# A change to a kernel

A Trainium2 kernel in raw Bass. Each change is traced through the code before it is run; then its result is given, and at the end why.

## The inputs

The reference program's inputs, by name, type and shape:

~~~text
L0_attn_x: float32 [4, 1024, 128]
L0_attn_slope_rate: float32 [8, 1, 1]
L0_attn_qkvu_w: float32 [512, 128]
L0_attn_qkvu_b: float32 [512]
L0_attn_out_w: float32 [128, 128]
L0_attn_out_b: float32 [128]
L0_attn_theta: float32 [8, 1, 16]
L0_ffn_wqkv: float32 [2, 128, 1536]
L0_ffn_q_scale: float32 [2, 64]
L0_ffn_k_scale: float32 [2, 64]
L0_ffn_wo: float32 [2, 512, 128]
L0_ffn_ln_g: float32 [2, 128]
L0_ffn_ln_b: float32 [2, 128]
L0_ffn_w1: float32 [2, 128, 682]
L0_ffn_b1: float32 [2, 682]
L0_ffn_w2: float32 [2, 341, 128]
L0_ffn_b2: float32 [2, 128]
L1_attn_wave_w: float32 [16, 128]
L1_attn_wave_b: float32 [16]
L1_attn_kernel_w: float32 [512, 128]
L1_attn_kernel_b: float32 [512]
L1_attn_out_w: float32 [128, 128]
L1_ffn_gate_w: float32 [128, 8]
L1_ffn_gate_b: float32 [8]
L1_ffn_w1: float32 [8, 128, 128]
L1_ffn_b1: float32 [8, 128]
L1_ffn_w2: float32 [8, 128, 128]
L1_ffn_b2: float32 [8, 128]
L1_ffn_w3: float32 [8, 128, 128]
L1_ffn_b3: float32 [8, 128]
~~~

## The kernel

This version passes the check below. Parts that the changes do not touch are left out, as marked.

~~~python
import math
from contextlib import ExitStack
import concourse.bass as bass
from concourse import mybir
F32 = mybir.dt.float32
BF16 = mybir.dt.bfloat16
I32 = mybir.dt.int32
U32 = mybir.dt.uint32
ALU = mybir.AluOpType
ACT = mybir.ActivationFunctionType
AXX = mybir.AxisListType.X
P = 128
B, N, D = 4, 1024, 128
T = N // P
BLK = 512
J = N // BLK
TB = BLK // P
LN_EPS = 1e-5
H, HD = 8, 16
G = 2
RMS_EPS = 1e-6
TWO_PI_HI, TWO_PI_MID, TWO_PI_LO = 6.28125, 0.0019350051879882812, 3.0199159819e-07
PI_IN = 3.1415925
ROUND = 12582912.0
LAYERS, HB, DH, WIN = 2, 8, 64, 64
INNER = HB * DH
PAIRS = HB // 2
HID = int(D * 4 * 2 / 3)
FB = -(-HID // P)
FW = [min(P, HID - P * i) for i in range(FB)]
HALF = P // 2
MASKED = -1e30
S, KS = 33, 64
CW = 2 * H + H * S
SC = 3
NCH = S // SC
CHUNKS = T * NCH
BCH = TB * NCH
GB = 5
LAG = 2
AHEAD_CHUNKS = 9
HALF_TABLE = 2 * NCH - 1
E_ = 8
EARLY = B - 1
def ap3(tensor_ap, dims):
    return bass.AP(tensor=tensor_ap.tensor, offset=tensor_ap.offset, ap=[tensor_ap.ap[0]] + [list(d) for d in dims])
def plan(steps):
    where, nxt, turns = {}, {}, {}
    for part_, b, what, *a in steps:
        for key, pool in KEYS[part_][what](*a):
            i = nxt.get(pool, 0)
            bank = pool[i % len(pool)]
            nxt[pool] = i + 1
            where[(b, *key)] = (bank, turns.get(bank, 0))
            turns[bank] = turns.get(bank, 0) + 1
    return where, turns
PROJ, SCORE, TURN, CB = ("pa", "pb"), ("sc",), ("ta", "tb"), ("c0", "c1")
PERIOD = 29.0
OPENING, LATE_OPENING, TAIL_AT = 7.0, 4.0, 22.0
SECOND_LAYER = 9.0
AT = {
# ... lines 62 to 65 left out
DENSE = (0.5, 0.59, 0.8)
HEAD_AT, GATHER_AT, GATHER_END = 20.8, 22.8, 44.0
NEXT_AT, NEXT_GATHER, NEXT_END = 17.3, 18.98, 20.78
SUM_LAG = 0.4
NORMS = (0, 1, 2, 3, 4, 6, 5, 7)
def norm_steps(m):
    return [("mean", m), ("var", m)]
def feed_forward_steps(l, j):
    return norm_steps(2 + 2 * l + j) + [("ff", l, j, f) for f in range(FB)] + [("down", l, j)]
def opening_steps():
    steps = [("zero",), ("xT",)] + [("kq", i) for i in range(2 * J * G)] + [("vu",), ("kt",), ("u",), ("KV",), ("E", 0), ("E", 1), ("heads", 0), ("E", 2), ("heads", 1)]
    steps += [("square", 0), ("E", 3), ("heads", 2), ("rms", 0), ("heads", 3), ("y", 0), ("square", 1), ("ao", 0), ("rms", 1), ("mean", 0), ("y", 1), ("var", 0), ("ao", 1)]
    return steps + [("mean", 1), ("shift", 0, 0), ("var", 1), ("shift", 0, 1)]
# ... lines 79 to 81 left out
    for i, step in enumerate(opening):
# ... lines 83 to 88 left out
        for what, phase in at.items():
# ... lines 90 to 106 left out
    for i, step in enumerate(steps[:HEAD]):
        out.append((NEXT_AT + (NEXT_GATHER - NEXT_AT) * i / HEAD, step))
    for i, step in enumerate(late):
# ... lines 110 to 119 left out
def schedule(e):
    out = []
    for b in range(B):
        out += [(PERIOD * b + time, ("first", b, *step)) for time, step in first_times(e)]
        out += [(PERIOD * b + time, ("second", b, *step)) for time, step in second_times() if b < B - 1 or time < TAIL_AT]
    return [step for _, step in sorted(out, key=lambda x: x[0])] + tail_steps()
def when(what, *a):
    if what == "w":
        return NCH * (a[0] - 1) + NCH // 2
    return BCH * (a[0] + 1) - 1 if what in ("cT", "co") else a[0]
def second_head(j):
    return [("x2t", j)] + [("wk", t) for t in range(TB * j, TB * (j + 1))] + [("pos", j)]
# ... lines 132 to 138 left out
        if n >= LAG:
            steps.append(("acc", n - LAG))
            if (n - LAG + 1) % BCH == 0:
                j = (n - LAG) // BCH
                steps += [("cT", j), ("co", j)]
        if n == HALF_TABLE - GB:
            steps += second_head(1)
    return steps
HEAD = 2 + TB + 1
CLEAR = 12
QE = E_ * EARLY * J
QL = QE + E_
QA = QL + E_
def expert_part(q):
    if q < QE:
        e, k = divmod(q, EARLY * J)
        return e, k // J, k % J
    return (q - QE) % E_, EARLY, (q - QE) // E_
def gating_steps(m):
    return [("x3T", m, j) for j in range(J)] + [("lg", m, j) for j in range(J)] + [("soft", m), ("rank", m), ("iT", m)]
def moe_steps(q0, q1, stages):
    out = []
    for q in range(q0, q1 + len(stages) - 1):
        for lag, what in enumerate(stages):
            if q0 <= q - lag < q1:
                out.append((what, q - lag))
    return out
def merge(main, side):
    out, done = [], 0
    for i, step in enumerate(main):
        out.append(step)
        while done < len(side) and (done + 1) * len(main) <= (i + 1) * len(side):
            out.append(side[done])
            done += 1
    return out + side[done:]
def tail_steps():
    late = second_head(1)
    done = {step for time, step in second_times() if time < TAIL_AT}
    second = [("second", B - 1, *x) for x in late + [x for x in second_steps() if x not in late] if x not in done]
    beside = [s for m in range(EARLY) for s in gating_steps(m)] + moe_steps(0, QE, ("h1", "h2", "y", "vs"))
    beside += [("x3T", EARLY, 0), ("lg", EARLY, 0)] + moe_steps(QE, QL, ("h1", "h2", "y"))
    last = moe_steps(QL, QA, ("h1", "h2", "y"))
    behind = [("x3T", EARLY, 1), ("lg", EARLY, 1)] + last[:3] + [("soft", EARLY), ("rank", EARLY)] + last[3:]
    behind += [("vs", q) for q in range(QE, QA)] + [("iT", EARLY)]
    h = len([x for x in late if x not in done])
    k = len(second) - CLEAR
    return second[:h] + merge(second[h:k], [("moe", B, *x) for x in beside]) + second[k:] + [("moe", B, *x) for x in behind]
FIRST_KEYS = {
    "xT": lambda: [(("xT", j), PROJ) for j in range(J)],
    "kq": lambda i: [(("kq", i), PROJ)],
    "zero": lambda: [],
    "vu": lambda: [(("vu", j), PROJ) for j in range(J)],
    "u": lambda: [(("u", j), PROJ) for j in range(J)],
# ... lines 192 to 214 left out
SECOND_KEYS = {
# ... lines 216 to 219 left out
    "co": lambda j: [(("co", j), ("c1",))],
}
MOE_BANKS = ("pa", "pb", "ta", "tb")
FINAL = ("c0", "c1", "pa", "pb", "ta", "tb", "c0", "c1")
MOE_KEYS = {
    "soft": lambda m: [(("pT", m), MOE_BANKS)],
    "rank": lambda m: [],
    "iT": lambda m: [(("iT", m, j), MOE_BANKS) for j in range(J)],
    **{k: (lambda k: lambda *i: [((k, *i), MOE_BANKS)])(k) for k in ("x3T", "lg", "h1", "h2", "y")},
    "vs": lambda q: [],
}
KEYS = {"first": FIRST_KEYS, "second": SECOND_KEYS, "moe": MOE_KEYS}
def build(nc, A):
    where, turns = plan(schedule("pe"))
    with ExitStack() as ctx:
        def sb(name, shape, dt=F32):
            return ctx.enter_context(nc.sbuf_tensor(name, shape, dt))
        psum = {n: ctx.enter_context(nc.psum_tensor(n, [P, BLK], F32)) for n in ("pa", "pb", "ta", "tb", "c0", "c1")}
        psum["sc"] = ctx.enter_context(nc.psum_tensor("sc", [P, 2, BLK], F32))
# ... lines 239 to 269 left out
        def col(i, rows=P):
            return cols[0:rows, i:i + 1]
# ... lines 272 to 279 left out
        keyT = sb("keyT", [P, 2, 2, PAIRS, HALF])
# ... lines 281 to 283 left out
        SIZE_A, SIZE_C = 11264, 9632
# ... lines 285 to 287 left out
        def part(which, *shape):
            n = 1
            for s in shape:
                n *= s
            at = used[which]
            used[which] = at + n
            v = (pool_c if which == "c" else pool_a)[:, at:at + n]
            if len(shape) == 1:
                return v
            names = " ".join(f"d{i}" for i in range(len(shape)))
            return v.rearrange(f"p ({names}) -> p {names}", **{f"d{i}": s for i, s in enumerate(shape)})
# ... lines 299 to 305 left out
        KV = part("a", T, D)
# ... lines 307 to 316 left out
        PT = part("b", 2, PAIRS, 2, P)
# ... lines 318 to 343 left out
        x3 = x2tok
# ... lines 345 to 347 left out
        prT, wt = (gates[:, k].rearrange("p m (t e) -> p m t e", t=T) for k in (2, 3))
        fin = pool_c[:, 0:B * N].rearrange("p (t d) -> p t d", d=D)
# ... lines 350 to 352 left out
        frs, fnb, ftmp = few[:, 8:10, :], few[:, 10, :], few[:, 11, :]
        x3T = pool_a[:, 5 * N:9 * N].rearrange("p (m n) -> p m n", m=B)
# ... lines 355 to 360 left out
        vm = vmix.rearrange("p a h d -> p (a h d)")
        def ys(q):
            if QE <= q < QL:
                return ys8[:, q - QE, :]
            return csy[:, (q - QL) % 4, :] if q >= QL + 4 else ys4[:, (q - QL if q >= QL else q) % 4, :]
        def indT(m, at, n):
            return (vm[0:E_] if m == EARLY else wq[0:E_, N * m:N * (m + 1)])[:, at:at + n]
        mw = rot.rearrange("p l t a w c -> p l (t a w c)").rearrange("p l (e i d) -> p (l e) i d", i=4, d=D)
        rk1 = lnc[:, 0, :].rearrange("p (t e f) -> p t e f", t=T, e=E_)
        rk2 = lnc[:, 1, :].rearrange("p (t e f) -> p t e f", t=T, e=E_)
        def lgS(m):
            return (x1, xb)[m % 2][0:E_, 1:1 + N]
        vacc = sb("vacc", [P, E_])
        v8 = sb("v8", [E_, D])
        assert max(used["a"], used["b"]) <= SIZE_A and used["c"] <= SIZE_C, used
        posr = pool_c[:, 0:N]
        ang = pool_c[:, N:3 * N].rearrange("p (g n) -> p g n", g=G)
        kk = pool_c[:, 3 * N:5 * N].rearrange("p (g n) -> p g n", g=G)
        rbase = pool_c[:, 5 * N:7 * N].rearrange("p (t c) -> p t c", t=T)
        qkscale = pool_c[:, 7 * N:7 * N + 512].rearrange("p (l c) -> p l c", l=LAYERS)
        tri = pool_c[:, 8 * N:8 * N + P]
        table = nc.dram_tensor("rows_of_x2", (N + 1, 2 * D), F32, kind="Internal").ap()
        x3_dram = nc.dram_tensor("x3_of_all", (B * N, D), F32, kind="Internal").ap()
        PER = {
            "x_loaded": 16, "a_rot": 8, "a_scan": 16, "a_state": 2, "a_zero": 1, "a_att": 1, "a_square": 2, "a_rstd": 2, "a_y": 3,
            "a_ln_square": 2, "a_ln_rstd": 2, "a_ln_out": 2, "ln_square": 6, "ln_rstd": 6, "ln_out": 6,
            "b_shift": 8, "b_square": 32, "b_ss": 32, "b_rn": 32, "b_cos": 16, "b_sin": 32, "b_qk": 16,
            "b_max": 16, "b_recip": 16, "b_mix0": 256, "b_mix1": 256, "b_newton": 48, "c_newton": 8, "f_shift": 9, "f_edge": 1, "f_hn": 4, "f_res": 2,
            "c_silu": 2, "c_act": 4, "c_pos": 26, "c_w": T, "c_table0": 48, "c_table1": 48, "c_prod": CHUNKS, "c_acc": CHUNKS - J,
            **{f"c_gather{i}": 16 * SC * -(-(CHUNKS - i) // GB) for i in range(GB)},
            "c_z": 2, "c_bn": 16, "c_rstd": 4, "c_x3": 8, "c_saved0": 16, "c_saved1": 16,
        }
        SEM = {n: ctx.enter_context(nc.semaphore(n)) for n in PER}
        MOE = {n: ctx.enter_context(nc.semaphore(f"d_{n}")) for n in ("x3", "max", "exp", "rank", "relu", "experts", "sum")}
        filled = {n: ctx.enter_context(nc.semaphore(f"{n}_filled")) for n in psum}
        drained = {n: ctx.enter_context(nc.semaphore(f"{n}_drained")) for n in psum}
        loaded0 = ctx.enter_context(nc.semaphore("first_weights_loaded"))
        loaded = ctx.enter_context(nc.semaphore("weights_loaded"))
        setup = {n: ctx.enter_context(nc.semaphore(f"setup_{n}")) for n in ("dve", "act", "pool", "ready")}
        last = {n: ctx.enter_context(nc.semaphore(f"final_{n}")) for n in ("filled", "vacc", "turned", "v8", "bn", "rstd", "newton", "out_a", "out_v", "stored")}
        def reach(eng, sem, value):
            if not isinstance(value, int) or value > 0:
                eng.wait_ge(sem, value)
                if not isinstance(value, int) and eng in (nc.gpsimd, nc.sync):
                    apart(eng)
        def apart(eng):
            eng.nop(nofuse=True)
        def norm(name, m):
            return ("a_" if m < 2 else "") + "ln_" + name, NORMS.index(m) - (0 if m < 2 else 2)
        def wait_norm(eng, name, m, b):
            sem, n = norm(name, m)
            wait(eng, sem, b, n + 1)
        def wait(eng, name, b, n):
            reach(eng, SEM[name], b * PER[name] + n)
        def wait_filled(eng, key, b):
            if b < 0:
                return
            bank, n = where[(b, *key)]
            reach(eng, filled[bank], n + 1)
            return psum[bank]
        def wait_drained(eng, key, b):
            if b >= 0:
                bank, n = where[(b, *key)]
                reach(eng, drained[bank], n + 1)
        def wait_free(eng, key, b):
            bank, n = where[(b, *key)]
            reach(eng, drained[bank], n)
            return psum[bank]
        def full(key, b):
            return filled[where[(b, *key)][0]]
        def empty(key, b):
            return drained[where[(b, *key)][0]]
        def moe_filled(eng, *key):
            return wait_filled(eng, key, B)
        def moe_drained(eng, *key):
            wait_drained(eng, key, B)
        def moe_free(eng, *key):
            return wait_free(eng, key, B)
        def moe_full(*key):
            return full(key, B)
        def moe_empty(*key):
            return empty(key, B)
        def run(eng, first, second, moe, order="pe"):
            for part_, b, *s in schedule(order):
                if part_ == "first":
                    first(b, *s)
                elif part_ == "second":
                    second(b, *s)
                else:
                    moe(*s)
        def chunk_added(eng, b, n):
            if n % BCH == BCH - 1:
                wait_filled(eng, ("sum", n // BCH), b)
            else:
                wait(eng, "c_acc", b, n + 1 - n // BCH)
        def attention_half(eng, b, j):
            if j:
                return wait_filled(eng, ("att",), b)[:, j, :]
            wait(eng, "a_att", b, 1)
            return psum["sc"][:, 0, :]
        def gel(l, j, f):
            return (lnc, lnq)[f % 2][:, (2 + 2 * l + j) % 2, :]
# ... lines 463 to 465 left out
        def at_start(b):
            return isinstance(b, int) and b == 0
        block = ctx.enter_context(nc.Block())
        @block.sync
        def _(sp):
            sp.wait_ge(setup["ready"], 1)
            def first(b, what, *a):
                if what == "xT" and not at_start(b):
                    wait(sp, "a_y", b - 1, 3)
                    sp.dma_start(xtok[:], A["batch"](A["x"], b)).then_inc(SEM["x_loaded"], 16)
                elif what == "v":
                    l, n = a
                    wait_drained(sp, ("vp", l, n), b)
                    i = T * l + n
                    for rows, at in ((slice(0, HALF), i % 3), (slice(HALF, P), (i + 1) % 3)):
                        sp.dma_start(vmix[rows, at], vring[rows, n % 2]).then_inc(SEM[f"b_mix{n % 2}"], 16)
            def second(b, what, *a):
                if what == "x2t":
                    j, = a
                    wait_drained(sp, ("x2t", j), b)
                    wait(sp, "c_prod", b, 0)
                    landed, half = SEM[f"c_table{j}"], x2tok[:, TB * j:TB * (j + 1), :]
                    rows = table[:, D:2 * D]
                    sp.dma_start(table[1 + BLK * j:1 + BLK * (j + 1), 0:D].rearrange("(t p) d -> p t d", p=P), half).then_inc(landed, 16)
                    sp.dma_start(rows[BLK * j:BLK * (j + 1)].rearrange("(t p) d -> p t d", p=P), half).then_inc(landed, 16)
                    if j == 0:
                        sp.dma_start(table[0:1, 0:D], x2tok[0:1, 0, :]).then_inc(landed, 16)
                    else:
                        sp.dma_start(rows[N:N + 1], x2tok[P - 1:P, T - 1, :]).then_inc(landed, 16)
                elif what == "co":
                    j, = a
                    wait(sp, "c_x3", b, TB * (j + 1))
                    sp.dma_start(A["batch"](A["flat"](x3_dram), b)[:, TB * j:TB * (j + 1), :], x3[:, TB * j:TB * (j + 1), :]).then_inc(SEM[f"c_saved{j}"], 16)
            def load_x3(m):
                for j in range(J):
                    sp.wait_ge(SEM[f"c_saved{j}"], 16 * (m + 1))
                if m:
                    moe_filled(sp, "x3T", m - 1, J - 1)
                else:
                    wait(sp, "a_y", B - 1, 3)
                sp.dma_start(xtok[:], A["batch"](x3_dram, m)).then_inc(MOE["x3"], 16)
            def moe(what, *a):
                if what == "x3T" and a == (0, 0):
                    load_x3(0)
                    wait(sp, "b_qk", B - 1, LAYERS * T)
                    for e in range(E_):
                        sp.dma_start(mw[:, e, 0:3, :], A["experts"][e]).then_inc(MOE["experts"], 16)
                        sp.dma_start(mw[:, e, 3, :], A["everywhere"](A["b3"], D * e, D)).then_inc(MOE["experts"], 16)
                elif what == "x3T" and a[1] == J - 1 and a[0] + 1 < EARLY:
                    load_x3(a[0] + 1)
            for dst, src in weight_loads[:n_first]:
                sp.dma_start(dst, src).then_inc(loaded0, 16)
            sp.dma_start(xtok[:], A["batch"](A["x"], 0)).then_inc(SEM["x_loaded"], 16)
            for dst, src in weight_loads[n_first:]:
                sp.dma_start(dst, src).then_inc(loaded, 16)
            run(sp, first, second, moe)
            for i in range(B * J):
                sp.wait_ge(last["out_v" if i % 2 else "out_a"], TB * (i // 2 + 1))
                sp.dma_start(A["outv"](i), fin[:, TB * i:TB * (i + 1), :]).then_inc(last["stored"], 16)
            for j in range(J):
                sp.wait_ge(SEM[f"c_saved{j}"], 16 * B)
            sp.wait_ge(last["stored"], 16 * B * J)
        @block.gpsimd
        def _(pool):
            pool.sem_inc(setup["ready"], 1)
            nc.gpsimd.memset(x1[:, 0:1], 0.0)
            nc.gpsimd.memset(xb[:, 0:1], 0.0)
            nc.gpsimd.memset(xm[:, 0:1], 0.0)
            nc.gpsimd.memset(keyT[:], 0.0)
            nc.gpsimd.memset(none[:], 0.0)
            nc.gpsimd.memset(vmix[:], 0.0)
            nc.gpsimd.memset(vacc[:], 0.0)
            nc.gpsimd.memset(meanw[:], 1.0 / D).then_inc(setup["pool"], 1)
            pool.wait_ge(setup["pool"], 1)
            def first(b, what, *a):
                if what == "zero":
                    wait_filled(pool, ("O", LAYERS - 1, T - 1), b - 1)
                    nc.gpsimd.memset(vp[:], 0.0).then_inc(SEM["a_zero"], 1)
            def gather(b, n):
                if n == 0:
                    wait(pool, "c_table0", b, 48)
                if n % BCH == 0:
                    wait(pool, "c_pos", b, 13 * (n // BCH + 1))
                if n == HALF_TABLE:
                    wait(pool, "c_table1", b, 48)
                if n >= GB:
                    chunk_added(pool, b, n - GB)
                else:
                    chunk_added(pool, b - 1, CHUNKS - 1 - (CHUNKS - 1 - n) % GB)
                t, c = divmod(n, NCH)
                for s in range(SC):
                    pool.indirect_dma_start(
                        gat[:, n % GB, s, :], None, table,
                        bass.IndirectOffsetOnAxis(ap=idx[:, t, SC * c + s:SC * c + s + 1], axis=0),
                    ).then_inc(SEM[f"c_gather{n % GB}"], 16)
            def second(b, what, *a):
                if what == "pos" and a[0] == 0:
                    for n in range(GB - 1):
                        gather(b, n)
                elif what == "w":
                    t, = a
                    wait(pool, "c_pos", b, 13 * (t // TB + 1))
                    wait(pool, "c_prod", b - (t < 2), NCH * (t - 1 + (T if t < 2 else 0)))
                    for c in range(2):
                        ins = nc.gpsimd.tensor_tensor(
                            wlh[:, t % 2, :, c, :], ap3(wk[:, t, 2 * H:], [[1, S], [S, H]]),
                            ap3(frac[:, S * t:, c], [[2, S], [0, H]]), ALU.mult)
                    ins.then_inc(SEM["c_w"], 1)
                elif what == "g":
                    n = a[0] + GB - 1
                    if n < CHUNKS:
                        gather(b, n)
            def moe(what, *a):
                pass
            run(pool, first, second, moe)
        @block.scalar
        def _(act):
            act.wait_ge(setup["ready"], 1)
            act.wait_ge(loaded0, 16 * n_first)
            def angles():
                act.wait_ge(setup["dve"], 8)
                for g in range(G):
                    nc.scalar.activation(csT[:, g, :], ang[:, g, :], ACT.Sin).then_inc(setup["act"], 1)
            def decays():
                act.wait_ge(loaded, 16 * n_loads)
                for h in range(H):
                    nc.scalar.activation(emask[:, h % 4, h // 4, :], tri, ACT.Exp, scale=slope[:, h:h + 1])
                nc.scalar.activation(es[:], slope_c[:], ACT.Exp).then_inc(setup["act"], 1)
            def log_exp():
                nc.scalar.preload_act_table_set("natural_log_exp_and_others")
            def copy_out(key, dst, b, view=None):
                src = wait_filled(act, key, b)
                nc.scalar.copy(dst, src[:, :] if view is None else view(src)).then_inc(empty(key, b), 1)
            def tiles(n):
                return lambda s: s[:, :].rearrange("p (a b) -> p a b", a=n)
# ... lines 601 to 723 left out
            def moe(what, *a):
# ... lines 725 to 728 left out
                elif what == "lg":
                    m, j = a
                    src = moe_filled(act, "lg", m, j)
                    if j == 0 and m >= 2:
                        moe_filled(act, "pT", m - 2)
                    nc.scalar.activation(lgS(m)[:, BLK * j:BLK * (j + 1)], src[0:E_, :], ACT.Identity, bias=gb[:]).then_inc(moe_empty("lg", m, j), 1)
                elif what == "soft":
                    m, = a
                    act.wait_ge(MOE["max"], 3 * m + 1)
                    nc.scalar.activation(lgS(m), lgS(m), ACT.Exp, bias=lgs[:, m, 0:1], accum_out=lgs[:, m, 1:2]).then_inc(MOE["exp"], 1)
                elif what == "iT":
                    m, = a
                    for j in range(J):
                        src = moe_filled(act, "iT", m, j)
                        nc.scalar.copy(indT(m, BLK * j, BLK), src[0:E_, :]).then_inc(moe_empty("iT", m, j), 1)
                elif what == "h1":
                    q, = a
                    src = moe_filled(act, "h1", q)
                    nc.scalar.activation(h1s[:, q % 2, :], src[:, :], ACT.Relu, bias=col(C1 + expert_part(q)[0])).then_inc(moe_empty("h1", q), 1)
                elif what == "h2":
                    q, = a
                    src = moe_filled(act, "h2", q)
                    nc.scalar.activation(h2s[:, q % 2, :], src[:, :], ACT.Relu, bias=col(C2 + expert_part(q)[0])).then_inc(moe_empty("h2", q), 1)
                elif what == "y":
                    q, = a
                    moe_drained(act, "y", q)
                    nc.scalar.activation(ys(q), ys(q), ACT.Relu).then_inc(MOE["relu"], 1)
            def token_rstd(sem, stats, logs, at):
                ts = slice(at, at + TB)
                stats()
                nc.scalar.activation(rst[:, 0, ts], mv[:, ts, 1], ACT.Ln, bias=col(EPS)).then_inc(sem, 1)
                logs()
                nc.scalar.activation(rst[:, 1, ts], rst[:, 0, ts], ACT.Exp, scale=-0.5).then_inc(sem, 1)
            run(act, first, second, moe, "act")
            for g in range(B):
                ts = slice(T * g, T * (g + 1))
                act.wait_ge(last["bn"], 2 * T * (g + 1))
                nc.scalar.activation(frs[:, 0, ts], fmv[:, ts, 1], ACT.Ln, bias=col(EPS)).then_inc(last["rstd"], 1)
                act.wait_ge(last["rstd"], 2 * g + 1)
                nc.scalar.activation(frs[:, 1, ts], frs[:, 0, ts], ACT.Exp, scale=-0.5).then_inc(last["rstd"], 1)
                act.wait_ge(last["newton"], 5 * (g + 1))
                for t in range(TB):
                    i = T * g + t
                    nc.scalar.activation(fin[:, i, :], psum[FINAL[2 * g]][:, P * t:P * (t + 1)], ACT.Identity, bias=fnb[:, i:i + 1],
                                         scale=frs[:, 1, i:i + 1]).then_inc(last["out_a"], 1)
        @block.vector
        def _(dve):
            V = nc.vector
            dve.wait_ge(setup["ready"], 1)
            dve.wait_ge(loaded0, 16 * n_first)
            for g in range(G):
                V.tensor_scalar(ang[:, g, :], posr, col(TH + g), None, ALU.mult)
            V.tensor_copy(identb[:], ident[:]).then_inc(setup["dve"], 1)
# ... lines 782 to 790 left out
            dve.wait_ge(setup["dve"], 7)
            V.tensor_scalar(ang[:, :, :], ang[:, :, :], -PI_IN, None, ALU.max).then_inc(setup["dve"], 1)
            def shift(dst, src, j, sem):
                V.tensor_copy(dst[0:64], src[0:64, 1 + BLK * j:1 + BLK * (j + 1)]).then_inc(SEM[sem], 1)
                V.tensor_copy(dst[64:P], src[64:P, BLK * j:BLK * (j + 1)]).then_inc(SEM[sem], 1)
            def block_of(x, j):
                return x[:, 1 + BLK * j:1 + BLK * (j + 1)]
            def polish(r, x, t, sem, done):
                V.scalar_tensor_tensor(t, x, -0.5, r, ALU.mult, ALU.mult).then_inc(sem, 1)
                done(1)
                V.tensor_tensor(t, t, r, ALU.mult).then_inc(sem, 1)
                done(2)
                V.scalar_tensor_tensor(r, t, 1.5, r, ALU.add, ALU.mult).then_inc(sem, 1)
                done(3)
# ... lines 805 to 966 left out
            def normalize(b, l, t):
                i = T * l + t
                wait(dve, "b_rn", b, 2 * i + 2)
                polish(ssq[:, t % 2, 1, :], ssq[:, t % 2, 0, :], newt[:, 0:16], SEM["b_newton"], lambda k: wait(dve, "b_newton", b, 3 * i + k))
                for w, key in enumerate((("qp", l, t), ("kp", l, t))):
                    src = wait_filled(dve, key, b)
                    V.tensor_tensor(qn[:, w], src[:, :].rearrange("p (h d) -> p h d", h=HB),
                                    ap3(ssq[:, t % 2, 1, HB * w:HB * (w + 1)], [[1, HB], [0, DH]]), ALU.mult).then_inc(empty(key, b), 1)
# ... lines 975 to 988 left out
            def token_polish(at, sem, done):
                ts = slice(at, at + TB)
                V.tensor_scalar(rst[:, 0, ts], mv[:, ts, 1], LN_EPS, None, ALU.add).then_inc(sem, 1)
                done(1)
                polish(rst[:, 1, ts], rst[:, 0, ts], newt[:, 0:TB], sem, lambda k: done(1 + k))
            def second(b, what, *a):
# ... lines 995 to 1010 left out
                elif what == "co":
# ... lines 1012 to 1024 left out
                    for t in range(TB * j, TB * (j + 1)):
                        V.tensor_scalar(x3[:, t, :], zc[:, t % TB, :], mv[:, t, 0:1], rst[:, 1, t:t + 1], ALU.subtract, ALU.mult).then_inc(SEM["c_x3"], 1)
            def moe(what, *a):
                if what == "soft":
                    m, = a
                    moe_drained(dve, "lg", m, J - 1)
                    V.tensor_reduce(lgs[:, m, 0:1], lgS(m), AXX, ALU.max, negate=True).then_inc(MOE["max"], 1)
                    dve.wait_ge(MOE["exp"], m + 1)
                    V.reciprocal(lgs[:, m, 2:3], lgs[:, m, 1:2]).then_inc(MOE["max"], 1)
                    dve.wait_ge(MOE["max"], 3 * m + 2)
                    V.tensor_scalar(lgS(m), lgS(m), lgs[:, m, 2:3], None, ALU.mult).then_inc(MOE["max"], 1)
                    src = moe_filled(dve, "pT", m)
                    V.tensor_copy(prT[:, m], src[:, 0:T * E_].rearrange("p (t e) -> p t e", t=T)).then_inc(moe_empty("pT", m), 1)
                elif what == "rank":
                    ranks(*a)
                elif what == "y":
                    q, = a
                    src = moe_filled(dve, "y", q)
                    V.tensor_tensor(ys(q).rearrange("p (t c) -> p t c", t=TB), src[:, :].rearrange("p (t c) -> p t c", t=TB),
                                    ap3(mw[:, expert_part(q)[0], 3, :], [[0, TB], [1, D]]), ALU.add).then_inc(moe_empty("y", q), 1)
            def positions(b, j):
                ts = slice(TB * j, TB * (j + 1))
                p4, l4, f4 = pos[:, ts], lo[:, ts], frac.rearrange("p (t s) c -> p t s c", t=T)[:, ts]
                wait(dve, "c_act", b, 2 * (j + 1))
                wait(dve, "c_w", b - 1, TB * (j + 1))
                def step(i, ins):
                    ins.then_inc(SEM["c_pos"], 1)
                    wait(dve, "c_pos", b, 13 * j + i)
                def spread(k):
                    return ap3(fp[:, k, ts], [[1, TB], [0, S]])
                step(1, V.tensor_reduce(fp[:, 0, ts], sgt[:, 0, ts], AXX, ALU.add))
                step(2, V.tensor_reduce(fp[:, 1, ts], sgt[:, 1, ts], AXX, ALU.add))
                step(3, V.tensor_scalar(fp[:, 2, ts], fp[:, 0, ts], 15.0 / H, 1.0, ALU.mult, ALU.add))
                step(4, V.scalar_tensor_tensor(fp[:, 3, ts], fp[:, 1, ts], 16.0 / H, base[:, ts], ALU.mult, ALU.add))
                step(5, V.tensor_tensor(p4, ap3(sidx[:], [[0, TB], [1, S]]), spread(2), ALU.mult))
                step(6, V.tensor_tensor(p4, p4, spread(3), ALU.add))
                step(7, V.tensor_scalar(p4, p4, 0.0, N - 1.0, ALU.max, ALU.min))
                step(8, V.tensor_scalar(l4, p4, ROUND, ROUND, ALU.add, ALU.subtract))
                step(9, V.tensor_tensor(f4[:, :, :, 0], l4, p4, ALU.is_gt))
                step(10, V.tensor_tensor(l4, l4, f4[:, :, :, 0], ALU.subtract))
                step(11, V.tensor_tensor(f4[:, :, :, 1], p4, l4, ALU.subtract))
                step(12, V.tensor_scalar(f4[:, :, :, 0], f4[:, :, :, 1], -1.0, 1.0, ALU.mult, ALU.add))
                wait(dve, f"c_gather{(BCH * (j + 1) - 1) % GB}", b - 1, 16 * SC * ((BCH * (j + 1) - 1) // GB + 1))
                V.tensor_scalar(idx[:, ts], l4, 1.0, None, ALU.add).then_inc(SEM["c_pos"], 1)
            def ranks(m):
                other = ap3(prT[:, m], [[E_, T], [0, E_], [1, E_]])
                own = ap3(prT[:, m], [[E_, T], [1, E_], [0, E_]])
                moe_drained(dve, "pT", m)
                def step(i, ins):
                    ins.then_inc(MOE["rank"], 1)
                    dve.wait_ge(MOE["rank"], 7 * m + i)
                step(1, V.tensor_tensor(rk1, other, own, ALU.is_gt))
                step(2, V.tensor_tensor(rk2, other, own, ALU.is_equal))
                step(3, V.tensor_tensor(rk2, rk2, ap3(ties[:], [[0, T], [E_, E_], [1, E_]]), ALU.mult))
                step(4, V.tensor_tensor(rk1, rk1, rk2, ALU.add))
                step(5, V.tensor_reduce(cnt[:, m], rk1.rearrange("p t e f -> p (t e) f"), AXX, ALU.add))
                step(6, V.tensor_scalar(ind[:, m], cnt[:, m], 1.5, None, ALU.is_lt))
                V.tensor_tensor(wt[:, m], ind[:, m].rearrange("p (t e) -> p t e", t=T), prT[:, m], ALU.mult).then_inc(MOE["rank"], 1)
            run(dve, first, second, moe, "dve")
            dve.wait_ge(MOE["sum"], 1)
            V.tensor_copy(vacc[:], psum["sc"][:, 0, 0:E_]).then_inc(last["vacc"], 1)
            dve.wait_ge(last["turned"], 1)
            V.tensor_copy(v8[:], psum["sc"][0:E_, 1, 0:D]).then_inc(last["v8"], 1)
            def final_bank(i):
                return psum[FINAL[i // TB]][:, P * (i % TB):P * (i % TB + 1)]
            def final_stats(g):
                dve.wait_ge(last["filled"], g + 1)
                for i in range(T * g, T * (g + 1)):
                    V.bn_stats(fbn[:, i, :], final_bank(i)).then_inc(last["bn"], 1)
                dve.wait_ge(last["bn"], 2 * T * g + T)
                for i in range(T * g, T * (g + 1)):
                    V.bn_aggr(fmv[:, i, :], fbn[:, i, :]).then_inc(last["bn"], 1)
            def final_norm(g):
                ts = slice(T * g, T * (g + 1))
                dve.wait_ge(last["rstd"], 2 * g + 2)
                V.tensor_scalar(frs[:, 0, ts], fmv[:, ts, 1], LN_EPS, None, ALU.add).then_inc(last["newton"], 1)
                dve.wait_ge(last["newton"], 5 * g + 1)
                polish(frs[:, 1, ts], frs[:, 0, ts], ftmp[:, ts], last["newton"], lambda k: dve.wait_ge(last["newton"], 5 * g + 1 + k))
                V.scalar_tensor_tensor(fnb[:, ts], fmv[:, ts, 0], -1.0, frs[:, 1, ts], ALU.mult, ALU.mult).then_inc(last["newton"], 1)
                for i in range(T * g + TB, T * (g + 1)):
                    V.tensor_scalar(fin[:, i, :], final_bank(i), fmv[:, i, 0:1], frs[:, 1, i:i + 1], ALU.subtract, ALU.mult).then_inc(last["out_v"], 1)
            for g in range(B):
                final_stats(g)
                if g:
                    final_norm(g - 1)
            final_norm(B - 1)
        @block.tensor
        def _(pe):
            pe.wait_ge(setup["ready"], 1)
# ... lines 1114 to 1116 left out
            PE = nc.tensor
            mm = PE.matmul
            def turn_tiles(out, src, n=TB):
                for i in range(n):
                    ins = PE.transpose(out[:, P * i:P * (i + 1)], src(i), ident[:])
                return ins
            def first(b, what, *a):
# ... lines 1124 to 1128 left out
                elif what == "kq":
# ... lines 1130 to 1134 left out
                    out = wait_free(pe, ("kq", i), b)
                    mm(out[:, :], wkq[:, w, P * g:P * (g + 1)], xin[:, BLK * j:BLK * (j + 1)], start=True, stop=True).then_inc(full(("kq", i), b), 1)
                elif what == "vu":
                    if at_start(b):
# ... lines 1139 to 1294 left out
            def block_of(x, j):
                return x[:, 1 + BLK * j:1 + BLK * (j + 1)]
# ... lines 1297 to 1341 left out
            def moe(what, *a):
# ... lines 1343 to 1349 left out
                    turn_tiles(out, lambda i: (xtok if m < EARLY else x3)[:, TB * j + i, :]).then_inc(moe_full("x3T", m, j), 1)
                elif what == "lg":
# ... lines 1352 to 1354 left out
                    out = moe_free(pe, "lg", m, j)
                    mm(out[0:E_, :], gw[:], x3T[:, m, BLK * j:BLK * (j + 1)], start=True, stop=True).then_inc(moe_full("lg", m, j), 1)
                elif what == "soft":
                    m, = a
                    pe.wait_ge(MOE["max"], 3 * m + 3)
                    out = moe_free(pe, "pT", m)
                    apart(pe)
# ... lines 1362 to 1364 left out
                elif what == "iT":
                    m, = a
                    pe.wait_ge(MOE["rank"], 7 * (m + 1))
                    for j in range(J):
                        out = moe_free(pe, "iT", m, j)
                        for i in range(TB):
                            t = TB * j + i
                            ins = PE.transpose(out[0:E_, P * i:P * (i + 1)], ind[:, m, E_ * t:E_ * (t + 1)], ident[:])
                        ins.then_inc(moe_full("iT", m, j), 1)
                elif what in ("h1", "h2", "y", "vs"):
                    expert(what, *a)
            def expert(what, q):
                e, m, j = expert_part(q)
                if what == "h1":
                    if q == 0:
                        pe.wait_ge(MOE["experts"], 32 * E_)
                elif what == "h2":
                    moe_drained(pe, "h1", q)
# ... lines 1383 to 1385 left out
                    apart(pe)
                else:
                    if q == 0:
                        pe.wait_ge(drained["sc"], turns["sc"])
                    pe.wait_ge(MOE["rank"], 7 * (m + 1))
                    pe.wait_ge(MOE["relu"], q + 1)
                if what == "vs":
                    for i in range(TB):
                        ins = mm(psum["sc"][:, 0, e:e + 1], ys(q)[:, P * i:P * (i + 1)], wt[:, m, TB * j + i, e:e + 1],
                                 start=(q == 0 and i == 0), stop=(q == QA - 1 and i == TB - 1), skip_group_check=True)
                    if q == QA - 1:
                        ins.then_inc(MOE["sum"], 1)
                    return
                out = moe_free(pe, what, q)
                if what == "h1":
                    ins = mm(out[:, :], mw[:, e, 0, :], x3T[:, m, BLK * j:BLK * (j + 1)], start=True, stop=True)
                elif what == "h2":
                    ins = mm(out[:, :], mw[:, e, 1, :], h1s[:, q % 2, :], start=True, stop=True)
                else:
                    for i in range(TB):
                        ins = mm(out[:, P * i:P * (i + 1)], h2s[:, q % 2, P * i:P * (i + 1)], mw[:, e, 2, :], start=True, stop=True)
                ins.then_inc(moe_full(what, q), 1)
            run(pe, first, second, moe)
            def final_tiles(g):
                return [(psum[FINAL[2 * g + j]][:, P * i:P * (i + 1)], BLK * j + P * i) for j in range(J) for i in range(TB)]
            def final_rows(g):
                for out, at in final_tiles(g):
                    PE.matmul(out, x3T[:, g, at:at + P], ident[:], start=(at % BLK == 0), stop=False, is_transpose=True, skip_group_check=True)
            def final_sums(g):
                for out, at in final_tiles(g):
                    ins = mm(out, indT(g, at, P), v8[:], start=False, stop=(at % BLK == BLK - P), skip_group_check=True)
                ins.then_inc(last["filled"], 1)
            for c in CB:
                pe.wait_ge(drained[c], turns[c])
            for bank in MOE_BANKS:
                pe.wait_ge(drained[bank], turns[bank])
            final_rows(0)
            pe.wait_ge(last["vacc"], 1)
            PE.transpose(psum["sc"][0:E_, 1, 0:D], vacc[:], ident[:]).then_inc(last["turned"], 1)
            final_rows(1)
            final_rows(2)
            pe.wait_ge(last["v8"], 1)
            for g in range(B):
                if g == B - 1:
                    pe.wait_ge(last["out_a"], TB)
                    pe.wait_ge(last["out_v"], TB)
                    final_rows(g)
                final_sums(g)
def kernel(**inputs):
    import numpy as np
    import concourse.bacc as _bacc
    from concourse.bass_utils import run_bass_kernel_spmd as _run
    f = lambda n: np.ascontiguousarray(np.asarray(inputs[n]))
    c = np.ascontiguousarray
    rows = np.array([(4 * g + r) * HD + d for g in range(G) for r in range(4) for _ in range(2) for d in range(HD)])
# ... lines 1441 to 1450 left out
    def pad(a, n, axis):
        width = [(0, 0)] * a.ndim
        width[axis] = (0, n - a.shape[axis])
        return np.pad(a, width)
# ... lines 1455 to 1468 left out
    phase = np.tile(np.repeat(np.array([np.pi / 2, 0.0], np.float32), HD), 4).reshape(P, 1)
    ones = np.ones((P, 1), np.float32)
# ... lines 1471 to 1487 left out
    sc = bs[None, :] ** power[:, None]
    sc = np.concatenate([sc, sc], -1)
# ... lines 1490 to 1508 left out
    for name, a in host.items():
        arrays[f"in_{name}"] = a
        dram[name] = nc.dram_tensor(f"in_{name}", a.shape, mybir.dt.from_np(a.dtype), kind="ExternalInput").ap()
    out = nc.dram_tensor("out", (B, N, D), F32, kind="ExternalOutput").ap()
    def everywhere(row, n):
        return bass.AP(tensor=row.tensor, offset=row.offset, ap=[[0, P], [1, n]])
# ... lines 1515 to 1528 left out
    def batch_of(t, b):
        rows_ = t[b * N:(b + 1) * N] if isinstance(b, int) else t[bass.ds(b * N, N)]
        return rows_.rearrange("(t p) d -> p t d", p=P)
    A = {"x": dram["x"].rearrange("b n d -> (b n) d"), "loads": loads, "batch": batch_of, "flat": lambda t: t,
# ... lines 1533 to 1539 left out
~~~

## The check

Each version is built for the chip and then run in the instruction-level simulator with its race detector on. The run must end, and the outputs must be finite and agree with the reference within bounds. A version can fail by a data race, a semaphore race, a deadlock, NaN or inf, wrong values, a read of memory that it has not written, or a refusal by the build. The simulator fills memory that was never written with NaN and refuses most reads of bytes that still belong to an earlier tile.

## Change 1, to the kernel above

~~~diff
--- before.py
+++ after.py
@@ -145,6 +145,7 @@
             steps += second_head(1)
     return steps
 HEAD = 2 + TB + 1
+OUT_A = 6
 CLEAR = 12
 QE = E_ * EARLY * J
 QL = QE + E_
@@ -178,8 +179,16 @@
     beside = [s for m in range(EARLY) for s in gating_steps(m)] + moe_steps(0, QE, ("h1", "h2", "y", "vs"))
     beside += [("x3T", EARLY, 0), ("lg", EARLY, 0)] + moe_steps(QE, QL, ("h1", "h2", "y"))
     last = moe_steps(QL, QA, ("h1", "h2", "y"))
-    behind = [("x3T", EARLY, 1), ("lg", EARLY, 1)] + last[:3] + [("soft", EARLY), ("rank", EARLY)] + last[3:]
-    behind += [("vs", q) for q in range(QE, QA)] + [("iT", EARLY)]
+    behind = [("x3T", EARLY, 1), ("lg", EARLY, 1)] + last[:3] + [("soft", EARLY), ("rank", EARLY)]
+    for i, step in enumerate(last[3:]):
+        behind.append(step)
+        if i % 2 and i < 2 * TB:
+            behind.append(("wa", i // 2))
+        if step[0] == "y" and step[1] >= QL + 2:
+            behind.append(("ws", step[1] - 2))
+        if i == 2 * TB:
+            behind.append(("iT", EARLY))
+    behind += [("ws", QA - 2), ("ws", QA - 1)]
     h = len([x for x in late if x not in done])
     k = len(second) - CLEAR
     return second[:h] + merge(second[h:k], [("moe", B, *x) for x in beside]) + second[k:] + [("moe", B, *x) for x in behind]
@@ -226,7 +235,7 @@
     "rank": lambda m: [],
     "iT": lambda m: [(("iT", m, j), MOE_BANKS) for j in range(J)],
     **{k: (lambda k: lambda *i: [((k, *i), MOE_BANKS)])(k) for k in ("x3T", "lg", "h1", "h2", "y")},
-    "vs": lambda q: [],
+    "vs": lambda q: [], "ws": lambda q: [], "wa": lambda i: [],
 }
 KEYS = {"first": FIRST_KEYS, "second": SECOND_KEYS, "moe": MOE_KEYS}
 def build(nc, A):
@@ -371,6 +380,8 @@
         def lgS(m):
             return (x1, xb)[m % 2][0:E_, 1:1 + N]
         vacc = sb("vacc", [P, E_])
+        ones = sb("ones", [P, 1])
+        wsum = keyT.rearrange("p a b c d -> p (a b c d)").rearrange("p (e d) -> p e d", e=E_)
         v8 = sb("v8", [E_, D])
         assert max(used["a"], used["b"]) <= SIZE_A and used["c"] <= SIZE_C, used
         posr = pool_c[:, 0:N]
@@ -391,7 +402,7 @@
             "c_z": 2, "c_bn": 16, "c_rstd": 4, "c_x3": 8, "c_saved0": 16, "c_saved1": 16,
         }
         SEM = {n: ctx.enter_context(nc.semaphore(n)) for n in PER}
-        MOE = {n: ctx.enter_context(nc.semaphore(f"d_{n}")) for n in ("x3", "max", "exp", "rank", "relu", "experts", "sum")}
+        MOE = {n: ctx.enter_context(nc.semaphore(f"d_{n}")) for n in ("x3", "max", "exp", "rank", "relu", "experts", "weighted", "sum")}
         filled = {n: ctx.enter_context(nc.semaphore(f"{n}_filled")) for n in psum}
         drained = {n: ctx.enter_context(nc.semaphore(f"{n}_drained")) for n in psum}
         loaded0 = ctx.enter_context(nc.semaphore("first_weights_loaded"))
@@ -520,7 +531,10 @@
                 sp.dma_start(dst, src).then_inc(loaded, 16)
             run(sp, first, second, moe)
             for i in range(B * J):
-                sp.wait_ge(last["out_v" if i % 2 else "out_a"], TB * (i // 2 + 1))
+                g, j = divmod(i, J)
+                sp.wait_ge(last["out_a"], OUT_A * g + (OUT_A if j else TB))
+                if j:
+                    sp.wait_ge(last["out_v"], (T - OUT_A) * (g + 1))
                 sp.dma_start(A["outv"](i), fin[:, TB * i:TB * (i + 1), :]).then_inc(last["stored"], 16)
             for j in range(J):
                 sp.wait_ge(SEM[f"c_saved{j}"], 16 * B)
@@ -535,6 +549,7 @@
             nc.gpsimd.memset(none[:], 0.0)
             nc.gpsimd.memset(vmix[:], 0.0)
             nc.gpsimd.memset(vacc[:], 0.0)
+            nc.gpsimd.memset(ones[:], 1.0)
             nc.gpsimd.memset(meanw[:], 1.0 / D).then_inc(setup["pool"], 1)
             pool.wait_ge(setup["pool"], 1)
             def first(b, what, *a):
@@ -767,9 +782,9 @@
                 act.wait_ge(last["rstd"], 2 * g + 1)
                 nc.scalar.activation(frs[:, 1, ts], frs[:, 0, ts], ACT.Exp, scale=-0.5).then_inc(last["rstd"], 1)
                 act.wait_ge(last["newton"], 5 * (g + 1))
-                for t in range(TB):
+                for t in range(OUT_A):
                     i = T * g + t
-                    nc.scalar.activation(fin[:, i, :], psum[FINAL[2 * g]][:, P * t:P * (t + 1)], ACT.Identity, bias=fnb[:, i:i + 1],
+                    nc.scalar.activation(fin[:, i, :], psum[FINAL[i // TB]][:, P * (t % TB):P * (t % TB + 1)], ACT.Identity, bias=fnb[:, i:i + 1],
                                          scale=frs[:, 1, i:i + 1]).then_inc(last["out_a"], 1)
         @block.vector
         def _(dve):
@@ -1037,11 +1052,32 @@
                     V.tensor_copy(prT[:, m], src[:, 0:T * E_].rearrange("p (t e) -> p t e", t=T)).then_inc(moe_empty("pT", m), 1)
                 elif what == "rank":
                     ranks(*a)
+                elif what == "wa":
+                    i, = a
+                    dve.wait_ge(MOE["rank"], 7 * B)
+                    dve.wait_ge(MOE["relu"], QL)
+                    for e in range(E_):
+                        weigh(E_ * i + e, QE + e, i, E_ * (i - 1) + e)
+                elif what == "ws":
+                    q, = a
+                    dve.wait_ge(MOE["relu"], q + 1)
+                    for i in range(TB):
+                        n = E_ * TB + TB * (q - QL) + i
+                        weigh(n, q, i, n - 1 if i else E_ * (TB - 1) + q - QL)
                 elif what == "y":
                     q, = a
                     src = moe_filled(dve, "y", q)
                     V.tensor_tensor(ys(q).rearrange("p (t c) -> p t c", t=TB), src[:, :].rearrange("p (t c) -> p t c", t=TB),
                                     ap3(mw[:, expert_part(q)[0], 3, :], [[0, TB], [1, D]]), ALU.add).then_inc(moe_empty("y", q), 1)
+            def weigh(n, q, i, last_of):
+                e, m, j = expert_part(q)
+                y, w = ys(q)[:, P * i:P * (i + 1)], wt[:, m, TB * j + i, e:e + 1]
+                if last_of < 0:
+                    ins = V.tensor_scalar(wsum[:, e, :], y, w, None, ALU.mult)
+                else:
+                    dve.wait_ge(MOE["weighted"], last_of + 1)
+                    ins = V.scalar_tensor_tensor(wsum[:, e, :], y, w, wsum[:, e, :], ALU.mult, ALU.add)
+                ins.then_inc(MOE["weighted"], 1)
             def positions(b, j):
                 ts = slice(TB * j, TB * (j + 1))
                 p4, l4, f4 = pos[:, ts], lo[:, ts], frac.rearrange("p (t s) c -> p t s c", t=T)[:, ts]
@@ -1101,7 +1137,7 @@
                 dve.wait_ge(last["newton"], 5 * g + 1)
                 polish(frs[:, 1, ts], frs[:, 0, ts], ftmp[:, ts], last["newton"], lambda k: dve.wait_ge(last["newton"], 5 * g + 1 + k))
                 V.scalar_tensor_tensor(fnb[:, ts], fmv[:, ts, 0], -1.0, frs[:, 1, ts], ALU.mult, ALU.mult).then_inc(last["newton"], 1)
-                for i in range(T * g + TB, T * (g + 1)):
+                for i in range(T * g + OUT_A, T * (g + 1)):
                     V.tensor_scalar(fin[:, i, :], final_bank(i), fmv[:, i, 0:1], frs[:, 1, i:i + 1], ALU.subtract, ALU.mult).then_inc(last["out_v"], 1)
             for g in range(B):
                 final_stats(g)
@@ -1392,9 +1428,7 @@
                 if what == "vs":
                     for i in range(TB):
                         ins = mm(psum["sc"][:, 0, e:e + 1], ys(q)[:, P * i:P * (i + 1)], wt[:, m, TB * j + i, e:e + 1],
-                                 start=(q == 0 and i == 0), stop=(q == QA - 1 and i == TB - 1), skip_group_check=True)
-                    if q == QA - 1:
-                        ins.then_inc(MOE["sum"], 1)
+                                 start=(q == 0 and i == 0), stop=False, skip_group_check=True)
                     return
                 out = moe_free(pe, what, q)
                 if what == "h1":
@@ -1419,16 +1453,19 @@
                 pe.wait_ge(drained[c], turns[c])
             for bank in MOE_BANKS:
                 pe.wait_ge(drained[bank], turns[bank])
-            final_rows(0)
+            for g in range(B - 1):
+                final_rows(g)
+            for e in range(E_):
+                pe.wait_ge(MOE["weighted"], E_ * TB + TB * (e + 1))
+                ins = mm(psum["sc"][:, 0, e:e + 1], wsum[:, e, :], ones[:], start=False, stop=(e == E_ - 1), skip_group_check=True)
+            ins.then_inc(MOE["sum"], 1)
             pe.wait_ge(last["vacc"], 1)
             PE.transpose(psum["sc"][0:E_, 1, 0:D], vacc[:], ident[:]).then_inc(last["turned"], 1)
-            final_rows(1)
-            final_rows(2)
             pe.wait_ge(last["v8"], 1)
             for g in range(B):
                 if g == B - 1:
-                    pe.wait_ge(last["out_a"], TB)
-                    pe.wait_ge(last["out_v"], TB)
+                    pe.wait_ge(last["out_a"], OUT_A)
+                    pe.wait_ge(last["out_v"], T - OUT_A)
                     final_rows(g)
                 final_sums(g)
 def kernel(**inputs):
~~~

### Trace

1. The hunks, in order.
- `OUT_A = 6`: new constant; T = 8, TB = 4.
- `tail_steps`: the "vs" steps for q = 48..63 go; "wa" 0..3, "ws" 56..63 and "iT" are interleaved into `last[3:]`. QE = 48, QL = 56, QA = 64.
- `MOE_KEYS`: "ws" and "wa" take no bank.
- New SBUF `ones` [128,1]; `wsum` is a view of `keyT`.
- New semaphore `MOE["weighted"]`.
- SP: new store waits on `out_a`, `out_v`.
- Pool: memset of `ones`.
- ACT final loop: six tiles per g, bank `FINAL[i // TB]`.
- DVE: "wa", "ws", `weigh`; touch `ys`, `wt`, `wsum`, `rank`, `relu`, `weighted`.
- DVE `final_norm`: tiles 8g+6, 8g+7.
- PE "vs": `stop=False`, the `sum` increment removed.
- PE tail: `final_rows(0..2)` first, eight matmuls into `sc`, new waits for g = 3.

2. Order of `last`. `moe_steps(56, 64)` gives h1 56; h1 57, h2 56; h1 58, h2 57, y56; and so on. In `last[3:]`: i=0 h1 58, 1 h2 57 (wa0), 2 y56, 3 h1 59 (wa1), 4 h2 58, 5 y57 (wa2), 6 h1 60, 7 h2 59 (wa3), 8 y58 (ws56, then iT), 11 y59 (ws57), 14 y60 (ws58), 17 y61 (ws59), then h2 63, y62 (ws60), y63 (ws61), and finally ws62, ws63. Every ws from 56 to 63 appears once, in rising order, after wa3.

3. `ys` slots. q = 48..55 use `ys8`, q = 56..59 use `ys4[0..3]`, q = 60..63 use `csy[0..3]`. No slot is rewritten within q ≥ 48. "wa" waits `relu >= 56`, "ws" waits `relu >= q + 1`; ACT increments once per y step, so each Relu has completed before its read. Relu q needs DVE's y add q, which stands earlier in DVE's list than ws q. No cycle arises from these waits.

4. The `weighted` count. "wa" i, e is n = 8i+e and waits for 8(i−1)+e+1, the previous write to the same `wsum[:, e]`; for i = 0 `last_of` is −8..−1, so it overwrites. "ws" 56: n = 32..35, the first waits 24+0+1 = 25, the others wait n. "ws" 63: n = 60..63, first waits 32. For q = 56+e, `expert_part` gives e and j = 1, which matches `q - QL`. PE waits 32+4(e+1): 36 for e=0, 64 for e=7. One engine increments, total 64. `wt[:, 3]` is ready by `rank >= 28`. The chain closes.

5. `wsum` shape and ownership. `keyT` holds 2·2·4·64 = 1024 floats per partition, which is 8 × 128. Its first write under the new name is the overwrite in wa0. Apart from Pool's opening memset, the other users of `keyT` lie in left-out lines, so their ordering against wa0 is not traced here. `ones` is set by Pool before the `meanw` memset that carries `setup["pool"]`; PE's opening waits (1114 to 1116) are left out.

6. The `sc` accumulation. Only vs q=0, i=0 has `start=True`; the eight new matmuls accumulate onto columns 0..7, all written before. `final_rows` starts groups in other banks. The matmul `wsum[:, e, :]`ᵀ × `ones` gives [128,1], the sum over tokens of w·y, the same quantity as before. Operands are fp32 in SBUF with a PSUM output. `sum` fires on the last matmul, and the Trainium skill, "TensorE: Matmul & The Clock Gate", states that matmuls complete in program order. The values agree with the old form.

7. Moved "iT". `where` comes from `plan(schedule("pe"))`, so the two iT banks rotate in at the new place. PE's iT waits `rank >= 28`, long issued. ACT copies into `vm[0:8]`; the old readers of `vmix` are left out. `final_rows(0..2)` run after the waits on `drained` for c0, c1, pa, pb, ta, tb, which covers all six banks they write.

8. Store waits. i=0 waits `out_a >= 4`; i=1 waits `out_a >= 6` and `out_v >= 2`; i=7 waits 24 and 8. ACT gives 6 per g, DVE 2 per g. Tiles 0..3, then 4..7, are covered. PE for g = 3 rewrites c0, c1 after `out_a >= 6` and `out_v >= 2`, covering all readers of g = 0.

9. Final banks for g = 0. ACT waits `newton >= 5`, then reads t = 0..3 from `FINAL[0]` = c0 and t = 4, 5 from `FINAL[1]` = c1, columns 0..255. DVE issues the `fnb` instruction that raises `newton` to 5, then at once reads i = 6, 7 through `final_bank`: c1, columns 256..511. Before the change ACT read only `FINAL[2g]` and DVE only `FINAL[2g+1]`. Both engines now read c1 over all 128 partitions.

10. Does anything order these c1 reads? ACT's last wait is `newton >= 5`, whose increment sits on the instruction before DVE's two reads; ACT never waits on `out_v`. DVE's waits in `final_norm` are `rstd` and `newton`, none on `out_a`. DVE's next waits, `filled` and `bn`, come after its reads. ACT's `rstd` and `bn` waits for g = 1 come after its c1 reads. So no semaphore links the two pairs in either direction. The Trainium skill, "PSUM — Partial Sum Buffer", states that ScalarE and VectorE touching one bank × quadrant at once raise `PSUM_COLLISION`, read against read included, and with disjoint columns too.

11. Timing and later trips. ACT has four activations on c0 before it reaches c1, while DVE's two reads start immediately, so in time DVE probably finishes first; that is a matter of speed and not of ordering. The same pattern repeats on pb (g=1), tb (g=2), c1 (g=3). DVE's `bn_stats` for g+1 read other banks than ACT's g, and for g = 3 they follow `filled >= 4`, which follows PE's `out_a >= 6`.

12. Weighing. Counts, shapes, accumulation flags and store waits close; no deadlock or wrong value shows in the printed lines. The fault is the unordered pair on bank c1 at g = 0: ACT's tiles 4, 5 against DVE's tiles 6, 7. The missing order exists on every schedule, though an actual overlap in time is only possible, which leaves some chance that the check lets it through. The `keyT` reuse rests on unseen lines and ranks below. The forecast is a PSUM bank conflict reported as a data race.

Verdict before the run: it fails with a data race (chance of passing: 22 in 100).

### Result

The version failed with a data race.

~~~text
PsumBankConflict: PSUM bank conflict (core 0): Activation READ(c1) and the earlier DVE READ(c1) both use PSUM bank 5, partitions 0-31, and nothing orders them: the earlier instruction is DVE instruction #2185 and engine Activation is only synchronized with DVE instructions through #2183.
Prior Instruction I-11901 : DVE TensorScalarPtr out=[dt.float32@pool_c_set+896:[[9632, 128], [1, 128]]] in=[dt.float32@c1_set+384:[[512, 128], [1, 128]], dt.float32@pool_c_set+4302:[[9632, 128], [1, 1]], dt.float32@pool_c_set+4391:[[9632, 128], [1, 1]]] op0=AluOpType.subtract reverse0=False op1=AluOpType.mult reverse1=False apply_transpose=False is_tensor_scalar_addr=False is_scalar_tensor_tensor=False is_tensor_tensor_scan=False negate_second_output=False  update:S[final_out_v]++1
Current Instruction I-7280 : ACT Activation out=[dt.float32@pool_c_set+512:[[9632, 128], [1, 128]]] in=[dt.float32@c1_set:[[512, 128], [1, 128]], dt.float32@pool_c_set+4420:[[9632, 128], [1, 1]], dt.float32@pool_c_set+4388:[[9632, 128], [1, 1]], 0] func=ActivationFunctionType.Identity  update:S[final_out_a]++1
~~~

## Trying a fix

Steps 9 and 10 found it: on c1, DVE #2185 reads offset 384 (tile 7), ACT reads offset 0 (tile 4), and `newton` covers DVE only through #2183. ACT needs `out_v` at 2(g+1) before tile 4; its c0 reads stay free.

~~~diff
--- before.py
+++ after.py
@@ -784,4 +784,6 @@
                 act.wait_ge(last["newton"], 5 * (g + 1))
                 for t in range(OUT_A):
+                    if t == TB:
+                        act.wait_ge(last["out_v"], (T - OUT_A) * (g + 1))
                     i = T * g + t
                     nc.scalar.activation(fin[:, i, :], psum[FINAL[i // TB]][:, P * (t % TB):P * (t % TB + 1)], ACT.Identity, bias=fnb[:, i:i + 1],
~~~

DVE raises `out_v` twice per g, so the wait for 2, 4, 6, 8 puts both DVE reads of c1, pb, tb and c1 before ACT's tiles 4 and 5. DVE reaches those reads straight after the fifth `newton` increment, without waiting for `out_a`, so no cycle arises. For g = 3, PE needs only the g = 0 counts. A fault later in the tail, hidden until now, is the remaining risk and looks small. Chance of passing: 91 in 100.

The patched version passed the check.

The run confirms that `out_v >= 2 * (g + 1)` before `t == TB` supplies the missing order; the patched version was not run on a chip. It cures the fault for every g, since the wait stands in the loop over g, directly before ACT's tiles 4 and 5, which share their bank with DVE's reads. ACT's queue is in order, so what follows those tiles on ACT is held back with them; tiles 0 to 3 of the same g are not. It gives up the overlap of those reads and keeps the six-to-two split.

## Why change 1 failed

The rule comes from the Trainium skill, "PSUM — Partial Sum Buffer": two engines that access one bank × quadrant at the same time collide, read against read and on disjoint columns too. The original kernel's output loops were protected by their split at `TB`, with ACT on `FINAL[2 * g]` and DVE on the other bank.

A chip would raise status 1004 and could read wrong data if the reads overlap in time; ACT's four c0 reads come first, so overlap depends on timing (not run).

The trace in hindsight. The forecast of a data race was right, and steps 9 and 10 decided it. Step 9's sentence on the banks before the change holds for the output loops: DVE's `bn_stats` reads both banks of each g in every version, and ACT's wait on `bn` orders those reads before its own. The result settles the doubt of step 12: the message objects that "nothing orders them", so DVE running first does not let the version through. Steps 5 and 7 rested on left-out lines (other users of `keyT` and `vmix`, PE's opening waits for `ones`), and the timing in step 11 was a guess. The patched version keeps the `keyT` reuse as `wsum`, and the check raised nothing there.

To carry over. When a change moves the point at which PSUM tiles are divided between ScalarE and VectorE, map each tile to its bank and its 32-partition quadrants, and check that the two engines share no bank × quadrant or that a semaphore orders their accesses; disjoint columns and read-only access do not make a shared bank × quadrant safe. Here every tile spans all 128 partitions, so the split has to fall on a bank boundary or be ordered.
